# A change to a kernel

A Trainium2 kernel in raw Bass. Each change is traced through the code before it is run; then its result is given, and at the end why.

## The inputs

From the reference program:

~~~python
kernel_name = 'mk_adaln_d1_jaxref_r8_4765b1'
~~~

The reference program's inputs, by name, type and shape:

~~~text
L0_attn_hidden_states: float32 [8, 256, 256]
L0_attn_Wq: float32 [256, 32, 64]
L0_attn_bq: float32 [32, 64]
L0_attn_Wk: float32 [256, 8, 64]
L0_attn_bk: float32 [8, 64]
L0_attn_Wv: float32 [256, 8, 64]
L0_attn_bv: float32 [8, 64]
L0_attn_Wo: float32 [32, 64, 256]
L0_attn_bo: float32 [256]
L0_attn_sinks: float32 [32]
L0_ffn_gate_w: float32 [256, 64]
L0_ffn_bias: float32 [64]
L0_ffn_w_gate: float32 [64, 256, 96]
L0_ffn_w_up: float32 [64, 256, 96]
L0_ffn_w_down: float32 [64, 96, 256]
L0_ffn_ws_gate: float32 [256, 96]
L0_ffn_ws_up: float32 [256, 96]
L0_ffn_ws_down: float32 [96, 256]
L0_c: float32 [8, 256]
L0_wmod: float32 [256, 1536]
~~~

## The kernel

This version passes the check below. Parts that the changes do not touch are left out, as marked.

~~~python
from contextlib import ExitStack
import numpy as np
import concourse.bass as bass
from concourse import mybir
F32, F32R, BF16, U32, I32 = (mybir.dt.float32, mybir.dt.float32r, mybir.dt.bfloat16,
                             mybir.dt.uint32, mybir.dt.int32)
ALU = mybir.AluOpType
ACT = mybir.ActivationFunctionType
AX = mybir.AxisListType
P = 128
B, S, M = 8, 256, 256
H, HKV, D = 32, 8, 64
R = H // HKV
NT = S // P
KM = M // P
QW = R * D
RW = QW + D
GW = RW + D
# ... lines 19 to 21 left out
E, K, F = 64, 6, 96
G, KG = 8, 4
CAP = 2 * (2 * 128 * K // E)
SLOTS = E * CAP
ROUTE_SCALE = 2.5
BIG = 1.0e30
NX = E + 2 * F
SEED = 0x5F3759DF
assert HKV == 8 and NT == 2 and KM == 2 and R == 4
class Tickets:
    def __init__(self):
# ... lines 33 to 38 left out
        self.section("second", round_units(1))
        at = self.seq
        self.section("mid", round_units("mid"))
        n = self.seq - at
        assert n % 2 == 0
        self.per = n // 2
# ... lines 45 to 51 stand in the diff
            self.seq += 1
            self.count[bank] += 1
            self.table[section, name] = bank, self.count[bank]
    def use(self, section, name, b):
        bank, v = self.table[section, name]
        if section == "mid":
            return bank, v + (b - 2) * self.per, v + (b - 2) * self.per - 1
        return bank, v, v - 1 if v > 1 else None
AHEAD = 2
MID_ROUNDS = B - 3
NG_ALL = B * HKV
# ... lines 63 to 69 stand in the diff
    ffn = b is not None and b != 0
    names = []
    if exists(n - 2):
        names.append(f"AT{tag}")
    if exists(n - 1):
# ... lines 75 to 77 left out
    if ffn and tag in MID_AT:
        names.append(MID_AT[tag])
    if b is not None and b != B - 1 and tag == NORM_AT:
        names.append("H")
    if exists(n + 1):
        names.append(f"KT{tag}")
    if ffn and tag in END_AT:
        names.append(END_AT[tag])
    return names
def round_units(b):
    names = []
    for l in range(HKV):
        names += step_units(NG_ALL // 2 if b == "mid" else b * HKV + AHEAD + l, l, b)
    return names
def build(nc, t):
    xbuf = nc.dram_tensor("expert_rows_in", [SLOTS, M], F32, kind="Internal").ap()
    ybuf = nc.dram_tensor("expert_rows_out", [SLOTS, M], F32, kind="Internal").ap()
    mod_dram = nc.dram_tensor("modulation", [B, 6, M], F32, kind="Internal").ap()
    with ExitStack() as ctx:
        def sb(name, shape, dt=F32, c=ctx):
            return c.enter_context(nc.sbuf_tensor(name, shape, dt))
        x = sb("x", [P, B * NT, M])
# ... lines 100 to 117 stand in the diff
                ident_r=sa("ident_r", [P, P], F32R), ident_b=sa("ident_b", [P, P], BF16),
                ones_b=sa("ones_b", [P, P], BF16), tri_b=sa("tri_b", [P, P], BF16),
                mask_b=sa("mask_b", [P, NT, P], BF16),
                sink=sa("sink", [P, HKV, R]), neg_sink=sa("neg_sink", [P, HKV, R]),
                w_router=sa("w_router", [P, KM, NX]), w_sdown=sa("w_sdown", [F, M]),
                r_bias=sa("r_bias", [P, E]), slot_base=sa("slot_base", [P, E]),
                mean=sa("mean", [P, B * NT]), rstd=sa("rstd", [P, B * NT]),
                nmr=sa("nmr", [P, B * NT]),
            )
            late = {n: c.enter_context(nc.semaphore(n)) for n in ("wo_in", "zero_out", "ffn_in", "first_mod_in")}
            zero = sa("zero", [P, M])
            k["mod_a"] = sa("mod_a", [P, 2, M])
            setup(nc, t, k, late, zero, xbuf, mod_dram)
            attention(nc, t, k, w, late, xbuf, mod_dram)
        experts(nc, t, w, x, ident, slot_index, slot_weight, xbuf, ybuf, mod_dram)
def split(dve_or_pool, hi, lo, full):
    return dve_or_pool.tensor_tensor(lo, full, hi.bitcast(F32), ALU.subtract)
def wait_alone(eng, semaphore, value, met):
    if not isinstance(value, int):
        value = eng.to_reg(value)
    eng.wait_ge(met, 1)
    eng.wait_ge(semaphore, value)
def setup(nc, t, k, late, zero, xbuf, mod_dram):
    with ExitStack() as c:
        def sb(name, shape, dt=F32):
            return c.enter_context(nc.sbuf_tensor(name, shape, dt))
        def sem(name):
            return c.enter_context(nc.semaphore(name))
        w_raw = sb("w_raw", [P, HKV, KM, GW])
# ... lines 147 to 163 left out
        small_in, x_in, mod_in = (sem(n) for n in ("small_in", "x_in", "mod_in"))
        w_in = [sem(f"w_in{g}") for g in range(HKV)]
        const_in, zeroed = sem("const_in"), sem("zeroed")
        cond_exp, cond_step, cond_turned, cond_copied = (sem(n) for n in ("cond_exp", "cond_step", "cond_turned", "cond_copied"))
        mod_done, mod_step, mod_out, hi_done, lo_done = (sem(n) for n in ("mod_done", "mod_step", "mod_out", "hi_done", "lo_done"))
        stat_step, std_done, eps_set, neg_done, idr_done = (sem(n) for n in ("stat_step", "std_done", "eps_set", "neg_done", "idr_done"))
# ... lines 170 to 173 left out
        def _(sp):
# ... lines 175 to 188 left out
            sp.dma_start(k["mod_a"][:], mod_dram[0:1, 0:2].to_broadcast((P, 2, M))).then_inc(late["first_mod_in"], 16)
# ... lines 190 to 199 left out
            sp.dma_start(xbuf.rearrange("(p n) m -> p n m", p=P),
                         zero[:].unsqueeze(1).to_broadcast((P, SLOTS // P, M))).then_inc(late["zero_out"], 16)
            sp.wait_ge(const_in, 16 * N_CONST)
        @block.gpsimd
        def _(pool):
            pool.memset(zero[:], 0.0).then_inc(zeroed, 1)
            for g in range(DVE_LO, HKV):
                pool.wait_ge(hi_done, g + 1)
                split(nc.gpsimd, k["w_hi"][:, :, g], k["w_lo"][:, :, g], w_raw[:, g]).then_inc(lo_done, 1)
        @block.scalar
        def _(act):
# ... lines 211 to 214 left out
            for g in range(HKV):
                act.wait_ge(w_in[g], 16)
                nc.scalar.activation(k["w_hi"][:, :, g], w_raw[:, g], ACT.Copy).then_inc(hi_done, 1)
# ... lines 218 to 221 left out
        def _(dve):
# ... lines 223 to 247 left out
            nc.vector.tensor_scalar(sign[:], gates, 0.0, 2.0, ALU.is_ge, ALU.mult).then_inc(mod_step, 1)
            nc.vector.scalar_tensor_tensor(size[:], gates, -1.0, gates, ALU.mult, ALU.max).then_inc(mod_step, 1)
# ... lines 250 to 253 left out
            nc.vector.tensor_tensor(gates, size[:], sign[:], ALU.mult).then_inc(mod_step, 2)
# ... lines 255 to 270 left out
            nc.vector.memset(k["ones_b"][:], 1.0).then_inc(idr_done, 1)
            for g in range(DVE_LO):
                dve.wait_ge(hi_done, g + 1)
                split(nc.vector, k["w_hi"][:, :, g], k["w_lo"][:, :, g], w_raw[:, g]).then_inc(lo_done, 1)
# ... lines 275 to 288 left out
def attention(nc, t, k, w, late, xbuf, mod_dram):
    x, ident = k["x"], k["ident"]
    tickets = Tickets()
    with ExitStack() as c:
        def sb(name, shape, dt=F32):
            return c.enter_context(nc.sbuf_tensor(name, shape, dt))
        def psum(name, shape):
            return c.enter_context(nc.psum_tensor(name, shape, F32))
        def sem(name):
            return c.enter_context(nc.semaphore(name))
# ... lines 299 to 319 left out
        mod_b = sb("mod_b", [P, 3, M])
# ... lines 321 to 327 left out
        h2 = sb("h2", [P, NT, M])
        h2_t = sb("h2_t", [P, KM, S])
        rs = sb("rs", [P, NT, NX])
        sg = sb("sg", [P, NT, E + F])
        hs = sb("hs", [P, NT, F])
        hs_t = sb("hs_t", [F, S])
# ... lines 334 to 347 left out
        weight = sb("weight", [P, NT, E])
        pos = sb("pos", [P, NT, E])
        valid = sb("valid", [P, NT, E])
        key = sb("key", [P, NT, E])
        ktop = sb("ktop", [P, NT, 8])
# ... lines 353 to 358 stand in the diff
        po = [psum(f"po{i}", [P, 512]) for i in range(NT)]
        op = psum("op", [P, NT, M])
        mod_a_in, mod_b_in, gate_a_in = sem("mod_a_in"), sem("mod_b_in"), sem("gate_a_in")
        preset, h_scaled, h_mult, h_ready, ht_hi_done, ht_ready = (
            sem(n) for n in ("preset", "h_scaled", "h_mult", "h_ready", "ht_hi_done", "ht_ready"))
        proj_done, proj_read, v_read, sin_done, cos_done, roped, qk_hi_done, qk_lo_done, key_again_done = (
            sem(n) for n in ("proj_done", "proj_read", "v_read", "sin_done", "cos_done", "roped", "qk_hi_done", "qk_lo_done", "key_again_done"))
        filled = [sem(f"filled{i}") for i in range(2)]
        drained = [sem(f"drained{i}") for i in range(2)]
        scores_done, row_max_done, neg_max_done, sink_arg_done, probs_done, sink_exp_done = (
            sem(n) for n in ("scores_done", "row_max_done", "neg_max_done", "sink_arg_done", "probs_done", "sink_exp_done"))
        pv_done, denom_done, heads_done, op_done = (sem(n) for n in ("pv_done", "denom_done", "heads_done", "op_done"))
        attn_read, attn_gated, x1_done, norm_step, seed_done, h2_scaled, h2_mult, h2_done = (
            sem(n) for n in ("attn_read", "attn_gated", "x1_done", "norm_step", "seed_done", "h2_scaled", "h2_mult", "h2_done"))
        sg_exp, rs_copied, sg_step, hs_step, shared_gated, x_done = (
# ... lines 374 to 379 stand in the diff
            for n in range(AHEAD):
                step("steps 0, 1", n, 0, n, None)
            for b, section in enumerate(("first", "second")):
                for l in range(HKV):
                    step(section, l, b, b * HKV + AHEAD + l, l)
            with eng.Fori(2, B - 1) as b:
                for l in range(HKV):
                    step("mid", l, b, b * HKV + AHEAD + l, l)
            for l in range(HKV):
                step("last", l, B - 1, (B - 1) * HKV + AHEAD + l, l)
            end()
        def n_par(l, n):
            return (n if l is None else l) % 2
        def group_of(l, n, lag):
            return (n if l is None else AHEAD + l) % HKV + lag & HKV - 1
        def batch_of(l, n, b, lag):
            return (n + lag) // HKV if l is None else b + (AHEAD + l + lag) // HKV
        def await_full(eng, section, name, b):
            bank, v, _ = tickets.use(section, name, b)
            eng.wait_ge(filled[bank], v)
            return bank
        def await_drained(eng, section, name, b):
            bank, v, _ = tickets.use(section, name, b)
# ... lines 403 to 408 stand in the diff
                sp.dma_start(mod_a[:], mod_dram[bass.ds(b, 1), 0:2].to_broadcast((P, 2, M))).then_inc(mod_a_in, 16)
            def load_gate(b):
                sp.dma_start(gate_a[:], mod_dram[bass.ds(b, 1), 2:3].to_broadcast((P, 1, M))).then_inc(gate_a_in, 16)
            def load_b(b):
                sp.dma_start(mod_b[:], mod_dram[bass.ds(b, 1), 3:6].to_broadcast((P, 3, M))).then_inc(mod_b_in, 16)
            def step(section, tag, b, n, l):
# ... lines 415 to 420 left out
                    load_gate(b)
                    if not isinstance(b, int) or b > 1:
                        sp.wait_ge(shared_gated, b - 1)
                    if section != "first":
                        load_b(b - 1)
# ... lines 426 to 436 stand in the diff
                pool.wait_ge(h_scaled, 2 * b + 2)
                if isinstance(b, int) and b == 0:
                    pool.wait_ge(late["first_mod_in"], 16)
                else:
                    pool.wait_ge(mod_a_in, 16 * b)
                nc.gpsimd.tensor_tensor(h_norm[:], h_norm[:], mod_a[:, 1:2].to_broadcast((P, NT, M)), ALU.mult)\
                    .then_inc(h_mult, 1)
                pool.wait_ge(h_mult, b + 1)
                nc.gpsimd.tensor_tensor(h_norm[:], h_norm[:], mod_a[:, 0:1].to_broadcast((P, NT, M)), ALU.add)\
                    .then_inc(h_ready, 2)
            def rope_cos(n, i):
# ... lines 448 to 450 left out
                nc.gpsimd.tensor_tensor(rope_a[:, i].rearrange("p (h d) -> p h d", d=D),
                                        qk_raw[:, i].rearrange("p (h d) -> p h d", d=D),
                                        k["cos"][:, i:i + 1].to_broadcast((P, R + 1, D)), ALU.mult).then_inc(cos_done, 1)
            def rope_add(n, i):
                pool.wait_ge(cos_done, 2 * n + i + 1)
                pool.wait_ge(sin_done, 2 * n + i + 1)
                nc.gpsimd.tensor_tensor(rope_a[:, i], rope_a[:, i], rope_b[:, i], ALU.add).then_inc(roped, 1)
# ... lines 458 to 462 left out
            def residual(b):
                pool.wait_ge(attn_read, b + 1)
                pool.wait_ge(gate_a_in, 16 * (b + 1))
                nc.gpsimd.tensor_tensor(attn[:], attn[:], gate_a[:].to_broadcast((P, NT, M)), ALU.mult)\
                    .then_inc(attn_gated, 1)
# ... lines 468 to 481 stand in the diff
                nc.gpsimd.tensor_tensor(hs[:], sg[:, :, E:], rs[:, :, E:E + F], ALU.mult).then_inc(hs_step, 1)
                pool.wait_ge(hs_step, 2 * b + 1)
                nc.gpsimd.tensor_tensor(hs[:], hs[:], rs[:, :, E + F:], ALU.mult).then_inc(hs_step, 1)
            def add_shared(b):
# ... lines 486 to 499 stand in the diff
                nxt = l is not None and section != "last"
                if exists(n + 2):
                    rope_cos(n + 2, 0)
                    rope_add(n + 2, 0)
                    rope_cos(n + 2, 1)
                    rope_lo(n + 2, n_par(l, n), 0)
                    rope_add(n + 2, 1)
                if ffn and l == 7:
                    scatter(b - 1, pairs[10:])
# ... lines 509 to 515 stand in the diff
                    shared_act(b - 1)
                if ffn and l == 5:
                    scatter(b - 1, pairs[:5])
                if ffn and l == 6:
                    scatter(b - 1, pairs[5:10])
                if l == 7:
                    residual(b)
                if ffn and l == 7:
                    add_shared(b - 1)
            def start():
                norm_modulate(0)
                for n in range(2):
                    for i in range(NT):
                        rope_cos(n, i)
# ... lines 530 to 540 stand in the diff
            def copy_out(section, name, b, dst, width=512, rows=P):
                bank = await_full(act, section, name, b)
                nc.scalar.activation(dst, tb[bank][0:rows, 0:width], ACT.Copy).then_inc(drained[bank], 1)
            def norm_scale(b):
                if not isinstance(b, int) or b > 0:
                    act.wait_ge(ht_ready, b)
                for i in range(NT):
                    nc.scalar.activation(h_norm[:, i], x[:, bass.ds(b * NT + i, 1)], ACT.Identity,
                                         bias=k["nmr"][:, bass.ds(b * NT + i, 1)],
                                         scale=k["rstd"][:, bass.ds(b * NT + i, 1)]).then_inc(h_scaled, 1)
            def ht_high(section, name, b, nb):
                bank = await_full(act, section, name, b)
                nc.scalar.activation(ht_hi[:].rearrange("p k s -> p (k s)"), tb[bank][:, :], ACT.Copy)\
# ... lines 554 to 564 left out
            def positions_out(section, b, fb):
                bank = await_full(act, section, "POS", b)
                if not isinstance(fb, int) or fb > 0:
                    act.wait_ge(index_done, fb)
                nc.scalar.activation(pos[:].rearrange("p i e -> p (i e)"), tb[bank][:, 0:NT * E], ACT.Copy)\
                    .then_inc(pos_copied, 1)
                act.wait_ge(pos_copied, fb + 1)
                act.sem_inc(drained[bank], 1)
# ... lines 573 to 580 left out
            def norm2_scale(b):
                act.wait_ge(norm_step, NORM_STEPS * (b + 1))
                if not isinstance(b, int) or b > 0:
                    act.wait_ge(scattered, 16 * NT * K * b)
                for i in range(NT):
                    nc.scalar.activation(h2[:, i], x[:, bass.ds(b * NT + i, 1)], ACT.Identity,
                                         bias=nmr2[:, i:i + 1], scale=y2[:, i:i + 1]).then_inc(h2_scaled, 1)
            def router_out(section, b, fb):
                bank = await_full(act, section, "RS", b)
                full = tb[bank][:, :].rearrange("p (i n) -> p i n", i=NT)
                nc.scalar.activation(sg[:], full[:, :, 0:E + F], ACT.Exp, scale=-1.0).then_inc(sg_exp, 1)
# ... lines 592 to 594 left out
            def step(section, tag, b, n, l):
# ... lines 596 to 634 left out
            def start():
                act.wait_ge(preset, 1)
                norm_scale(0)
                ht_high("start", "H", 0, 0)
                for n in range(2):
                    for i in range(NT):
                        qk_high(n, n, i)
                turn_q("start", ["Q0", "Q1"], 0, 0)
                copy_out("start", "KT", 0, k_t[:, 0])
            def end():
# ... lines 645 to 651 left out
        def _(dve):
            def copy_out(section, name, b, dst, width=512):
                bank = await_full(dve, section, name, b)
                nc.vector.tensor_copy(dst, tb[bank][:, 0:width]).then_inc(drained[bank], 1)
            def ht_low(section, name, b, nb):
                bank, v_, _ = tickets.use(section, name, b)
                dve.wait_ge(ht_hi_done, nb + 1)
                split(nc.vector, ht_hi[:].rearrange("p k s -> p (k s)"), ht_lo[:].rearrange("p k s -> p (k s)"),
                      tb[bank][:, :]).then_inc(ht_ready, 1)
                dve.wait_ge(ht_ready, nb + 1)
                dve.sem_inc(drained[bank], 1)
            def add_bias(n, g, quad, i):
                dve.wait_ge(proj_done, 2 * n + i + 1)
# ... lines 665 to 670 left out
            def rope_sin(n, i):
# ... lines 672 to 677 left out
                nc.vector.tensor_tensor(b2, q2, sn, ALU.mult).then_inc(sin_done, 1)
# ... lines 679 to 682 left out
            def negate_maxima(n, g, par, i):
                dve.wait_ge(row_max_done, 2 * (2 * n + i) + 2)
                nc.vector.scalar_tensor_tensor(neg_max[:, par, i], row_max[:, par, i], -1.0,
                                               k["neg_sink"][:, g], ALU.mult, ALU.min).then_inc(neg_max_done, 1)
# ... lines 687 to 691 left out
            def normalise(n, par, i):
# ... lines 693 to 701 left out
                nc.vector.tensor_tensor(heads[:, par, i].rearrange("p (h d) -> p h d", d=D), full[:, :, 0:D],
                                        d.to_broadcast((P, R, D)), ALU.mult).then_inc(heads_done, 1)
            def attention_out(b):
                dve.wait_ge(op_done, HKV * (b + 1))
# ... lines 706 to 711 left out
            class Chain:
                def __init__(self, semaphore, total):
                    self.semaphore, self.total, self.done = semaphore, total, 0
                def __call__(self, fb, *instructions):
                    for ins in instructions:
                        ins.then_inc(self.semaphore, 1)
                        self.done += 1
                    wait_apart(dve, self.semaphore, self.total * fb + self.done)
# ... lines 720 to 723 left out
            def norm2_stats(b):
                dve.wait_ge(x1_done, b + 1)
                if not isinstance(b, int) or b > 0:
                    dve.wait_ge(h2_scaled, 2 * b)
# ... lines 728 to 749 left out
            def release_rs(section, b, fb):
                bank, _, _ = tickets.use(section, "RS", b)
                dve.wait_ge(rs_copied, fb + 1)
                dve.sem_inc(drained[bank], 1)
# ... lines 754 to 764 left out
            def route_candidates(fb):
# ... lines 766 to 768 left out
                pick(fb, nc.vector.tensor_tensor(each(cand), each(cand), gneg[:].unsqueeze(3).to_broadcast(full), ALU.add))
            def route_experts(fb):
                pick(fb, *[nc.vector.max(etop[:, i], cand[:, i]) for i in two])
                pick(fb, nc.vector.memset(etop[:, :, K:], -BIG))
                pick(fb, *[nc.vector.match_replace(erep[:, i], etop[:, i], cand[:, i], -2.0 * BIG) for i in two])
                pick(fb, nc.vector.tensor_tensor(erep[:], erep[:], cand[:], ALU.not_equal))
                pick(fb, nc.vector.tensor_tensor(each(sel), each(erep), gmask[:].unsqueeze(3).to_broadcast(full), ALU.mult))
                dve.sem_inc(sel_done, 1)
            def route_weights(fb):
                pick(fb, nc.vector.tensor_tensor(weight[:], sg[:, :, 0:E], sel[:], ALU.mult))
                pick(fb, nc.vector.tensor_reduce(wsum[:], weight[:], AX.X, ALU.add))
                pick(fb, nc.vector.reciprocal(wsum[:], wsum[:]))
                pick(fb, nc.vector.scalar_tensor_tensor(weight[:], weight[:], ROUTE_SCALE,
                                                        wsum[:].unsqueeze(2).to_broadcast((P, NT, E)), ALU.mult, ALU.mult))
            def route_slots(fb):
                dve.wait_ge(pos_copied, fb + 1)
                pick(fb, nc.vector.scalar_tensor_tensor(valid[:], pos[:], float(CAP), sel[:], ALU.is_lt, ALU.mult),
                     nc.vector.tensor_tensor(key[:], pos[:], k["slot_base"][:].unsqueeze(1).to_broadcast((P, NT, E)), ALU.add),
                     nc.vector.tensor_tensor(taken[:], taken[:], sel[:, 0], ALU.add))
                pick(fb, nc.vector.tensor_tensor(key[:], key[:], valid[:], ALU.mult),
                     nc.vector.tensor_tensor(weight[:], weight[:], valid[:], ALU.mult),
                     nc.vector.tensor_tensor(taken[:], taken[:], sel[:, 1], ALU.add))
                pick(fb, *[nc.vector.max(ktop[:, i], key[:, i]) for i in two])
            def route_index(fb):
                if not isinstance(fb, int) or fb > 0:
                    dve.wait_ge(scattered, 16 * NT * K * fb)
                pick(fb, nc.vector.tensor_scalar(kmiss[:], ktop[:], 0.0, 1.0e6, ALU.is_equal, ALU.mult))
                pick(fb, nc.vector.scalar_tensor_tensor(kmiss[:], ktop[:], -1.0, kmiss[:], ALU.add, ALU.add))
# ... lines 797 to 802 stand in the diff
                                                 ktop[:, i, 0:K].unsqueeze(2).to_broadcast(wide), ALU.is_equal))
                pick(fb, nc.vector.tensor_tensor(match[:], match[:], weight[:, i:i + 1].to_broadcast(wide), ALU.mult))
                pick(fb, nc.vector.tensor_reduce(k["slot_weight"][:, bass.ds(fb * NT + i, 1)], match[:].unsqueeze(1),
                                                 AX.X, ALU.add))
            def shared_out(section, b, fb):
                bank = await_full(dve, section, "SD", b)
                if not isinstance(fb, int) or fb > 0:
                    dve.wait_ge(x_done, fb)
                nc.vector.tensor_tensor(shared[:], tb[bank][:, :].rearrange("p (i m) -> p i m", i=NT),
                                        mod_b[:, 2:3].to_broadcast((P, NT, M)), ALU.mult).then_inc(shared_gated, 1)
                dve.wait_ge(shared_gated, fb + 1)
                dve.sem_inc(drained[bank], 1)
            def ffn_part(section, b, l, at):
                fb = b - 1
                if (l, at) == (0, 0):
# ... lines 818 to 820 left out
                if (l, at) == (0, 1):
                    norm2_newton(fb)
                if (l, at) == (0, 2):
                    norm2_newton(fb)
                    norm2_shift(fb)
                if (l, at) == (2, 1):
                    sigmoid_scores(fb)
                    release_rs(section, b, fb)
                if (l, at) == (2, 2):
# ... lines 830 to 846 left out
            def step(section, tag, b, n, l):
# ... lines 848 to 883 left out
            def start():
                nc.vector.memset(v[:, :, :, D:D + 1], 1.0)
                nc.vector.memset(taken[:], 0.0)
                nc.vector.memset(gscore[:, :, G:], -BIG).then_inc(preset, 1)
                ht_low("start", "H", 0, 0)
                for n in range(2):
                    for i in range(NT):
                        add_bias(n, n, n, i)
                        rope_sin(n, i)
            def end():
                fb = B - 1
                norm2_stats(fb)
                norm2_guess(fb)
# ... lines 897 to 902 stand in the diff
                route_bests(fb)
# ... lines 904 to 915 stand in the diff
            def claim(section, name, b):
                bank, _, before = tickets.use(section, name, b)
                if before is not None:
                    pe.wait_ge(drained[bank], before)
                return bank
            def turn_norm(section, name, b, nb):
                pe.wait_ge(h_ready, 2 * nb + 2)
                bank = claim(section, name, b)
                for m in range(KM):
                    for i in range(NT):
                        last = nc.tensor.transpose(tb[bank][:, m * S + i * P:m * S + (i + 1) * P],
                                                   h_norm[:, i, m * P:(m + 1) * P], ident[:])
                last.then_inc(filled[bank], 1)
            def project(nb, n, g, i):
# ... lines 930 to 934 left out
                terms = [(a, w, m) for m in range(KM) for a, w in
                         ((ht_hi, k["w_hi"]), (ht_hi, k["w_lo"]), (ht_lo, k["w_hi"]))]
                for j, (a, w, m) in enumerate(terms):
                    last = nc.tensor.matmul(pj[:, 0:GW], a[:, m, rows], w[:, m, g],
                                            start=(j == 0), stop=(j == len(terms) - 1))
                last.then_inc(proj_done, 1)
            def turn_q(section, name, b, n, par, i):
                pe.wait_ge(qk_lo_done, 2 * n + i + 1)
                bank = claim(section, name, b)
# ... lines 944 to 947 left out
                last.then_inc(filled[bank], 1)
            def turn_k(section, name, b, n, par):
# ... lines 950 to 956 left out
                last.then_inc(filled[bank], 1)
# ... lines 958 to 973 left out
            def turn_probs(section, name, b, n, par, h):
# ... lines 975 to 981 left out
                last.then_inc(filled[bank], 1)
# ... lines 983 to 994 left out
            def turn_heads(section, name, b, n, par):
# ... lines 996 to 1001 left out
                last.then_inc(filled[bank], 1)
# ... lines 1003 to 1015 left out
            def turn_norm2(section, b, fb):
                pe.wait_ge(h2_done, fb + 1)
# ... lines 1018 to 1022 left out
                last.then_inc(filled[bank], 1)
            def router(section, b):
                await_drained(pe, section, "H2T", b)
# ... lines 1026 to 1032 left out
                last.then_inc(filled[bank], 1)
            def turn_shared(section, b, fb):
# ... lines 1035 to 1038 left out
                last.then_inc(filled[bank], 1)
            def positions(section, b, fb):
# ... lines 1041 to 1045 left out
                    last = nc.tensor.matmul(out, k["ones_b"][:], taken[:], start=False, stop=(i == 0))
                    if i == 1:
                        last = nc.tensor.matmul(out, k["ones_b"][:], sel[:, 0], start=False, stop=True)
                last.then_inc(filled[bank], 1)
            def shared_down(section, b):
                await_drained(pe, section, "HST", b)
                bank = claim(section, "SD", b)
                for i in range(NT):
                    last = nc.tensor.matmul(tb[bank][:, i * M:(i + 1) * M], hs_t[:, i * P:(i + 1) * P],
                                            k["w_sdown"][:], start=True, stop=True)
                last.then_inc(filled[bank], 1)
            def step(section, tag, b, n, l):
# ... lines 1058 to 1095 left out
                if ffn and l == 5:
                    shared_down(section, b)
# ... lines 1098 to 1108 left out
            def start():
                pe.wait_ge(preset, 1)
                turn_norm("start", "H", 0, 0)
                for n in range(2):
                    for i in range(NT):
                        project(0, n, n, i)
                for i in range(NT):
                    turn_q("start", f"Q{i}", 0, 0, 0, i)
                turn_k("start", "KT", 0, 0, 0)
                for name in ("Q1", "KT"):
                    await_drained(pe, "start", name, 0)
            def end():
# ... lines 1121 to 1128 stand in the diff
    + (3 + 3 + NT) + (1 + 1 + 2) + 3 * NT
CHUNK = 4
CS = CHUNK * CAP
RING = 4
# ... lines 1133 to 1142 stand in the diff
        sp.dma_start(w["gate_up"][r][:, u], t[name].rearrange("e (p k) f -> p e (k f)", k=KM)[:, e])\
            .then_inc(w["gate_up_in"][r], 16)
def load_down(sp, t, w, a, r):
    sp.dma_start(w["down"][r][:], t["w_down"].rearrange("e f m -> f e m")[:, bass.ds(a * CHUNK, CHUNK)])\
        .then_inc(w["down_in"][r], 16)
def experts(nc, t, w, x, ident, slot_index, slot_weight, xbuf, ybuf, mod_dram):
    with ExitStack() as c:
        def sb(name, shape, dt=F32):
# ... lines 1151 to 1167 stand in the diff
        n_arrivals = sb("n_arrivals", [1, B // 2, 2], I32)
        gathered = sb("gathered", [P, 2, NT, K, M])
        index = sb("index", [P, 2, NT, 8], U32)
        wts = sb("wts", [P, 2, NT, K])
        total = sb("total", [P, 2, NT, M])
        gate = sb("gate", [P, B, M])
        result = sb("result", [P, 2, NT, M])
        pt, pg, ph, pd = ([c.enter_context(nc.psum_tensor(f"{n}{i}", [P, 512], F32)) for i in range(2)]
                          for n in ("pt", "pg", "ph", "pd"))
        rows_in = [sem(f"rows_in{i}") for i in range(RING)]
        turned, turned_out, hidden_done, exp_done, act_step, hid_done, hid_turned, hid_t_done, down_done = (
            sem(n) for n in ("turned", "turned_out", "hidden_done", "exp_done", "act_step", "hid_done", "hid_turned",
                             "hid_t_done", "down_done"))
        out_done, padded, stored = sem("out_done"), sem("padded"), [sem(f"stored{i}") for i in range(2)]
        flagged, counted, count_step = sem("flagged"), sem("counted"), sem("count_step")
        gate_in, cleared, picked, sum_step, result_done = (
            sem(n) for n in ("gate_in", "cleared", "picked", "sum_step", "result_done"))
        gathered_in, written, summed = ([sem(f"{n}{i}") for i in range(2)] for n in ("gathered_in", "written", "summed"))
        block = c.enter_context(nc.Block())
        y_rows = ybuf.rearrange("(e two s) m -> two s e m", two=2, s=CAP)
        x_rows = xbuf.rearrange("(a h s) m -> s a h m", h=2, s=HALF)
        def chunks(eng, step):
            for r in range(RING):
                step(r, r)
            with eng.Fori(1, NCHUNK // RING - 1) as i:
                for r in range(RING):
                    step(i * RING + r, r)
            for r in range(RING):
                step(NCHUNK - RING + r, r)
# ... lines 1197 to 1201 left out
        def _(sp):
            def load_rows(a, r):
                sp.dma_start(rows[:, r], x_rows[:, bass.ds(a, 1)]).then_inc(rows_in[r], 16)
            def refill(a, r):
                if exists(a + RING):
                    sp.wait_ge(turned, a + 1)
                    load_rows(a + RING, r)
                    sp.wait_ge(hidden_done, a + 1)
                    load_gate_up(sp, t, w, a + RING, r)
                if not is_first(a, 2) and exists(a - 2 + RING):
                    sp.wait_ge(down_done, a - 1)
# ... lines 1213 to 1221 stand in the diff
            with sp.Fori(0, B // 2) as i:
                for par in range(2):
                    b = i * 2 + par
                    sp.wait_ge(result_done, b + 1)
                    sp.dma_start(out[:, bass.ds(b * NT, NT)], result[:, par]).then_inc(written[par], 16)
# ... lines 1227 to 1229 left out
        def _(pe):
            pe.wait_ge(flagged, 2)
            nc.tensor.matmul(pd[1][0:1, 0:B * NT * K], ones[:], has_slot[:].rearrange("p n k -> p (n k)"),
                             start=True, stop=True).then_inc(counted, 1)
            def loads(a, r):
                return a // RING + 1 if isinstance(a, int) else (a - r) // RING + 1
            def turn_rows(a, r):
# ... lines 1237 to 1239 left out
                for m in range(KM):
                    for h in range(2):
                        src = rows[:, r, h].rearrange("s (p k) -> s k p", k=KM)[:, m]
# ... lines 1243 to 1245 left out
            def gate_up(a, r):
                par = r % 2
                pe.wait_ge(w["gate_up_in"][r], 32 * loads(a, r))
# ... lines 1249 to 1272 left out
            def down(a, r):
                par = r % 2
                pe.wait_ge(w["down_in"][r], 16 * loads(a, r))
# ... lines 1276 to 1286 left out
            def step(a, r):
# ... lines 1288 to 1303 left out
        def _(act):
            def rows_out(a, r):
# ... lines 1306 to 1308 left out
                nc.scalar.activation(rows_t[:, r % 2, :, 0:CS],
                                     pt[r % 2][:, 0:KM * CS].rearrange("p (k s) -> p k s", k=KM), ACT.Copy).then_inc(turned_out, 1)
# ... lines 1311 to 1322 left out
            def out(a, r):
# ... lines 1324 to 1330 left out
                pairs = bass.ds(a * (CHUNK // 2), CHUNK // 2)
# ... lines 1332 to 1334 left out
            def step(a, r):
# ... lines 1336 to 1349 left out
        def _(dve):
            nc.vector.memset(rows_t[:, :, :, CS:], 0.0).then_inc(padded, 1)
            nc.vector.memset(ones[:], 1.0).then_inc(flagged, 1)
            nc.vector.tensor_scalar(has_slot[:], slot_index[:, :, 0:K], float(SLOTS), None, ALU.is_lt).then_inc(flagged, 1)
            dve.wait_ge(counted, 1)
            nc.vector.tensor_scalar(any_slot[:].rearrange("o n k -> o (n k)"), pd[1][0:1, 0:B * NT * K], 0.0, None,
                                    ALU.is_gt).then_inc(count_step, 1)
            dve.wait_ge(count_step, 1)
            nc.vector.tensor_reduce(n_gathers[:], any_slot[:], AX.X, ALU.add).then_inc(count_step, 1)
# ... lines 1359 to 1362 left out
            nc.vector.tensor_reduce(arrived[:].rearrange("o i p -> o (i p)"),
                                    n_gathers[:].rearrange("o (b n) -> o b n", n=NT), AX.X, ALU.add).then_inc(count_step, 1)
            for i in range(1, B // 2):
                dve.wait_ge(count_step, 4 + i)
                nc.vector.tensor_tensor(arrived[:, i], arrived[:, i], arrived[:, i - 1], ALU.add).then_inc(count_step, 1)
# ... lines 1368 to 1370 left out
            def hidden(a, r):
# ... lines 1372 to 1378 left out
                nc.vector.tensor_tensor(ex[:, par], ex[:, par], both[:, :, 0], ALU.mult).then_inc(act_step, 1)
# ... lines 1380 to 1382 left out
                nc.vector.tensor_tensor(hid[:, par], ex[:, par], both[:, :, 1], ALU.mult).then_inc(hid_done, 1)
            def step(a, r):
# ... lines 1385 to 1391 left out
            def combine(b, par, i):
                nc.vector.tensor_copy(wts[:, par], slot_weight[:, bass.ds(b * NT, NT)]).then_inc(sum_step, 1)
# ... lines 1394 to 1405 left out
                dve.wait_ge(sum_step, STEPS * b + 1 + NT * K)
                dve.sem_inc(summed[par], 1)
                nc.vector.tensor_tensor(total[:, par], total[:, par], gate[:, bass.ds(b, 1)].to_broadcast((P, NT, M)),
                                        ALU.mult).then_inc(sum_step, 1)
# ... lines 1410 to 1420 left out
        def _(pool):
# ... lines 1422 to 1426 left out
            def gather_rows(par, n, j):
                nc.gpsimd.indirect_dma_start(
                    gathered[:, par, n, j], None, ybuf,
                    bass.IndirectOffsetOnAxis(ap=index[:, par, n, j:j + 1], axis=0),
                    bounds_check=SLOTS - 1, oob_is_err=False).then_inc(gathered_in[par], 16)
            def gather(b, par, i):
                if not isinstance(i, int):
                    pool.wait_ge(summed[par], i)
                nc.gpsimd.tensor_copy(index[:, par], slot_index[:, bass.ds(b * NT, NT)]).then_inc(picked, 1)
# ... lines 1436 to 1493 left out
~~~

## The check

Each version is built for the chip and then run in the instruction-level simulator with its race detector on. The run must end, and the outputs must be finite and agree with the reference within bounds. A version can fail by a data race, a semaphore race, a deadlock, NaN or inf, wrong values, a read of memory that it has not written, or a refusal by the build. The simulator fills memory that was never written with NaN and refuses most reads of bytes that still belong to an earlier tile. The race detector takes semaphore waits and drains, with what follows from them, as order. Queue order serves between TensorE's matmuls and transposes, except in the row-tile case below; on another engine it does not order a compute instruction's write after an earlier compute instruction's read, whatever the distance. It also counts as data races, when nothing orders them, two engines on one PSUM bank and 32-partition quadrant, reads included; two matmuls from different row tiles of one tiling mode into one bank and quadrant; and two Pool instructions in which different Q7 cores both read or both write the same 16 partitions, the cores being counted from each operand's start partition. A wait on an engine's compute instruction covers its earlier compute instructions. Most reads of SBUF or PSUM bytes last written under another tensor's name are refused, padding included.

## Change 1, to the kernel above

~~~diff
--- before.py
+++ after.py
@@ -45,7 +45,7 @@
         self.seq += (MID_ROUNDS - 1) * n
         self.count = [c + (MID_ROUNDS - 1) * self.per for c in self.count]
         self.section("last", round_units(B - 1))
-        self.section("end", FFN_UNITS)
+        self.section("end", ["H2T", "RS", "HST", "SD", "POS", "COUNT"])
     def section(self, section, names):
         for name in names:
             bank = self.seq % 2
@@ -63,7 +63,6 @@
 NORM_AT = 3
 MID_AT = {2: "RS", 4: "POS", 5: "SD"}
 END_AT = {1: "H2T", 3: "HST"}
-FFN_UNITS = ["H2T", "RS", "HST", "POS", "SD"]
 def exists(n):
     return not isinstance(n, int) or 0 <= n < NG_ALL
 def step_units(n, tag, b):
@@ -100,18 +99,16 @@
         ident = sb("ident", [P, P])
         slot_index = sb("slot_index", [P, B * NT, 8], U32)
         slot_weight = sb("slot_weight", [P, B * NT, K])
-        w = dict(
-            gate_up=[], down=[],
-            gate_up_in=[ctx.enter_context(nc.semaphore(f"gate_up_in{i}")) for i in range(RING)],
-            down_in=[ctx.enter_context(nc.semaphore(f"down_in{i}")) for i in range(RING)])
-        for r in range(PREFETCHED):
-            place_weights(sb, w, r)
+        base = nc.sbuf_base
+        w_hi = sb("w_hi", [P, KM, HKV, GW], F32R)
+        w_lo = sb("w_lo", [P, KM, HKV, GW], F32R)
+        w = expert_weights(nc, ctx, base, nc.sbuf_base)
         with ExitStack() as c:
             def sa(name, shape, dt=F32):
                 return sb(name, shape, dt, c)
             k = dict(
                 x=x, ident=ident, slot_index=slot_index, slot_weight=slot_weight,
-                w_hi=sa("w_hi", [P, KM, HKV, GW], F32R), w_lo=sa("w_lo", [P, KM, HKV, GW], F32R),
+                w_hi=w_hi, w_lo=w_lo,
                 wo=sa("wo", [P, H * D // P, M]),
                 bias=sa("bias", [P, HKV, GW]), bo=sa("bo", [P, M]),
                 cos=sa("cos", [P, NT, D]), sin=sa("sin", [P, NT, D]),
@@ -353,6 +350,10 @@
         match = sb("match", [P, K, E])
         kmiss = sb("kmiss", [P, NT, 8])
         scatter_index = sb("scatter_index", [P, NT, 8], U32)
+        has_slot = sb("has_slot", [P, NT, K], BF16)
+        any_slot = sb("any_slot", [1, NT, K])
+        counts_f = sb("counts_f", [1, NT])
+        n_scatters = sb("n_scatters", [1, NT], I32)
         pj = psum("pj", [P, 512])
         tb = [psum(f"tb{i}", [P, 512]) for i in range(2)]
         sc = [psum(f"sc{i}", [P, 2, S]) for i in range(2)]
@@ -374,6 +375,7 @@
             sem(n) for n in ("sg_exp", "rs_copied", "sg_step", "hs_step", "shared_gated", "x_done"))
         route_step, sel_done, pos_copied, scattered, index_done = (
             sem(n) for n in ("route_step", "sel_done", "pos_copied", "scattered", "index_done"))
+        slots_flagged, scatters_counted = sem("slots_flagged"), sem("scatters_counted")
         block = c.enter_context(nc.Block())
         def rounds(eng, step, start, end):
             start()
@@ -403,6 +405,12 @@
             eng.wait_ge(drained[bank], v)
         def wait_apart(eng, semaphore, value):
             wait_alone(eng, semaphore, value, preset)
+        def norm2_modulate(eng, b):
+            eng.wait_ge(h2_scaled, 2 * b + 2)
+            eng.wait_ge(mod_b_in, 16 * (b + 1))
+            eng.tensor_tensor(h2[:], h2[:], mod_b[:, 1:2].to_broadcast((P, NT, M)), ALU.mult).then_inc(h2_mult, 1)
+            eng.wait_ge(h2_mult, b + 1)
+            eng.tensor_tensor(h2[:], h2[:], mod_b[:, 0:1].to_broadcast((P, NT, M)), ALU.add).then_inc(h2_done, 1)
         @block.sync
         def _(sp):
             def load_a(b):
@@ -426,11 +434,11 @@
             def end():
                 sp.wait_ge(shared_gated, B - 1)
                 load_b(B - 1)
-            def start():
-                for r in range(PREFETCHED):
+                sp.wait_ge(proj_done, NT * NG_ALL)
+                for r in range(RING):
                     load_gate_up(sp, t, w, r, r)
                     load_down(sp, t, w, r, r)
-            rounds(sp, step, start, end)
+            rounds(sp, step, lambda: None, end)
         @block.gpsimd
         def _(pool):
             def norm_modulate(b):
@@ -468,14 +476,6 @@
                 wait_apart(pool, attn_gated, b + 1)
                 xb = x[:, bass.ds(b * NT, NT)]
                 nc.gpsimd.tensor_tensor(xb, xb, attn[:], ALU.add).then_inc(x1_done, 1)
-            def norm2_modulate(b):
-                pool.wait_ge(h2_scaled, 2 * b + 2)
-                pool.wait_ge(mod_b_in, 16 * (b + 1))
-                nc.gpsimd.tensor_tensor(h2[:], h2[:], mod_b[:, 1:2].to_broadcast((P, NT, M)), ALU.mult)\
-                    .then_inc(h2_mult, 1)
-                pool.wait_ge(h2_mult, b + 1)
-                nc.gpsimd.tensor_tensor(h2[:], h2[:], mod_b[:, 0:1].to_broadcast((P, NT, M)), ALU.add)\
-                    .then_inc(h2_done, 1)
             def shared_act(b):
                 pool.wait_ge(sg_step, 3 * b + 3)
                 pool.wait_ge(rs_copied, b + 1)
@@ -486,14 +486,16 @@
                 wait_apart(pool, shared_gated, b + 1)
                 xb = x[:, bass.ds(b * NT, NT)]
                 nc.gpsimd.tensor_tensor(xb, xb, shared[:], ALU.add).then_inc(x_done, 1)
+            def scatter_rows(i, j):
+                nc.gpsimd.indirect_dma_start(
+                    xbuf, bass.IndirectOffsetOnAxis(ap=scatter_index[:, i, j:j + 1], axis=0),
+                    h2[:, i], None, bounds_check=SLOTS - 1, oob_is_err=False).then_inc(scattered, 16)
             def scatter(b, pairs):
                 wait_apart(pool, index_done, b + 1)
                 if isinstance(b, int) and b == 0 and pairs[0] == (0, 0):
                     pool.wait_ge(late["zero_out"], 16)
                 for i, j in pairs:
-                    nc.gpsimd.indirect_dma_start(
-                        xbuf, bass.IndirectOffsetOnAxis(ap=scatter_index[:, i, j:j + 1], axis=0),
-                        h2[:, i], None, bounds_check=SLOTS - 1, oob_is_err=False).then_inc(scattered, 16)
+                    scatter_rows(i, j)
             pairs = [(i, j) for i in range(NT) for j in range(K)]
             def step(section, tag, b, n, l):
                 ffn = l is not None and section != "first"
@@ -509,7 +511,7 @@
                 if exists(n + 2):
                     rope_lo(n + 2, n_par(l, n), 1)
                 if ffn and l == 1:
-                    norm2_modulate(b - 1)
+                    norm2_modulate(pool, b - 1)
                 if nxt and l == 2:
                     norm_modulate(b + 1)
                 if ffn and l == 3:
@@ -530,11 +532,14 @@
                         rope_add(n, i)
                         rope_lo(n, n, i)
             def end():
-                norm2_modulate(B - 1)
                 shared_act(B - 1)
-                scatter(B - 1, pairs)
+                pool.wait_ge(scatters_counted, 3)
+                counts = [pool.value_load(n_scatters[0:1, i:i + 1], min_val=0, max_val=K) for i in range(NT)]
+                for i, j in pairs:
+                    with pool.If(counts[i] > j):
+                        scatter_rows(i, j)
                 add_shared(B - 1)
-                pool.wait_ge(scattered, 16 * NT * K * B)
+                pool.wait_ge(scattered, 16 * (NT * K * (B - 1) + counts[0] + counts[1]))
             rounds(pool, step, start, end)
         @block.scalar
         def _(act):
@@ -797,6 +802,16 @@
                 pick(fb, nc.vector.tensor_copy(scatter_index[:], kmiss[:]),
                      nc.vector.tensor_copy(k["slot_index"][:, bass.ds(fb * NT, NT)], kmiss[:]))
                 dve.sem_inc(index_done, 1)
+            def count_scatters():
+                nc.vector.tensor_scalar(has_slot[:], kmiss[:, :, 0:K], float(SLOTS), None, ALU.is_lt).then_inc(slots_flagged, 1)
+                bank = await_full(dve, "end", "COUNT", 0)
+                nc.vector.tensor_scalar(any_slot[:], tb[bank][0:1, 0:NT * K].rearrange("o (i k) -> o i k", i=NT), 0.0, None,
+                                        ALU.is_gt).then_inc(scatters_counted, 1)
+                dve.wait_ge(scatters_counted, 1)
+                dve.sem_inc(drained[bank], 1)
+                nc.vector.tensor_reduce(counts_f[:], any_slot[:], AX.X, ALU.add).then_inc(scatters_counted, 1)
+                dve.wait_ge(scatters_counted, 2)
+                nc.vector.tensor_copy(n_scatters[:], counts_f[:]).then_inc(scatters_counted, 1)
             def route_match(fb, i):
                 wide = (P, K, E)
                 pick(fb, nc.vector.tensor_tensor(match[:], key[:, i:i + 1].to_broadcast(wide),
@@ -897,6 +912,7 @@
                 for _ in range(3):
                     norm2_newton(fb)
                 norm2_shift(fb)
+                norm2_modulate(dve, fb)
                 sigmoid_scores(fb)
                 release_rs("end", 0, fb)
                 sigmoid_gate(fb)
@@ -904,12 +920,13 @@
                 route_groups(fb)
                 route_candidates(fb)
                 route_experts(fb)
+                shared_out("end", 0, fb)
                 route_weights(fb)
                 route_slots(fb)
                 route_index(fb)
+                count_scatters()
                 for i in two:
                     route_match(fb, i)
-                shared_out("end", 0, fb)
             rounds(dve, step, start, end)
         @block.tensor
         def _(pe):
@@ -1121,8 +1138,12 @@
                 turn_norm2("end", 0, B - 1)
                 router("end", 0)
                 turn_shared("end", 0, B - 1)
+                shared_down("end", 0)
                 positions("end", 0, B - 1)
-                shared_down("end", 0)
+                pe.wait_ge(slots_flagged, 1)
+                bank = claim("end", "COUNT", 0)
+                nc.tensor.matmul(tb[bank][0:1, 0:NT * K], k["ones_b"][:, 0:1], has_slot[:].rearrange("p i k -> p (i k)"),
+                                 start=True, stop=True).then_inc(filled[bank], 1)
             rounds(pe, step, start, end)
 NORM_STEPS = 2 * NT + 3 + 3 * 3 + 1
 ROUTE_STEPS = (1 + NT * G) + (1 + NT + 1 + NT) + (1 + 2 + 1) + (NT + 1 + NT + 1 + 1) + 4 \
@@ -1133,10 +1154,18 @@
 NCHUNK = E // CHUNK
 HALF = CS // 2
 PAIR_ROWS = P // 2
-PREFETCHED = 1
-def place_weights(sb, w, r):
-    w["gate_up"].append(sb(f"w_gate_up{r}", [P, 2, CHUNK, KM * F]))
-    w["down"].append(sb(f"w_down{r}", [F, CHUNK, M]))
+def expert_weights(nc, ctx, base, end):
+    w = dict(gate_up=[], down=[],
+             gate_up_in=[ctx.enter_context(nc.semaphore(f"gate_up_in{i}")) for i in range(RING)],
+             down_in=[ctx.enter_context(nc.semaphore(f"down_in{i}")) for i in range(RING)])
+    at = base
+    for r in range(RING):
+        w["gate_up"].append(nc.alloc_sbuf_tensor_at(f"w_gate_up{r}", [P, 2, CHUNK, KM * F], F32, offset=at))
+        at += 2 * CHUNK * KM * F * 4
+        w["down"].append(nc.alloc_sbuf_tensor_at(f"w_down{r}", [F, CHUNK, M], F32, offset=at))
+        at += CHUNK * M * 4
+    assert at <= end
+    return w
 def load_gate_up(sp, t, w, a, r):
     e = bass.ds(a * CHUNK, CHUNK)
     for u, name in enumerate(("w_gate", "w_up")):
@@ -1151,17 +1180,15 @@
             return c.enter_context(nc.sbuf_tensor(name, shape, dt))
         def sem(name):
             return c.enter_context(nc.semaphore(name))
-        for r in range(PREFETCHED, RING):
-            place_weights(sb, w, r)
         rows = sb("rows", [HALF, RING, 2, M])
         rows_t = sb("rows_t", [P, 2, KM, CS + PAIR_ROWS - CAP])
         ex = sb("ex", [P, 2, CHUNK // 2, F])
         hid = sb("hid", [P, 2, CHUNK // 2, F])
         hid_t = sb("hid_t", [F, 2, CHUNK // 2, P])
         out_rows = sb("out_rows", [P, 2, CHUNK // 2, M])
-        has_slot = sb("has_slot", [P, B * NT, K], BF16)
+        has_slot = sb("all_has_slot", [P, B * NT, K], BF16)
         ones = sb("ones", [P, 1], BF16)
-        any_slot = sb("any_slot", [1, B * NT, K])
+        any_slot = sb("all_any_slot", [1, B * NT, K])
         n_gathers = sb("n_gathers", [1, B * NT])
         n_gathers_i = sb("n_gathers_i", [1, B * NT], I32)
         arrived = sb("arrived", [1, B // 2, 2])
@@ -1213,9 +1240,6 @@
                     load_down(sp, t, w, a - 2 + RING, (r - 2) % RING)
             for r in range(RING):
                 load_rows(r, r)
-                if r >= PREFETCHED:
-                    load_gate_up(sp, t, w, r, r)
-                    load_down(sp, t, w, r, r)
             sp.dma_start(gate[:], mod_dram[:, 5].unsqueeze(0).to_broadcast((P, B, M))).then_inc(gate_in, 16)
             chunks(sp, refill)
             out = t["out"].rearrange("(t p) m -> p t m", p=P)
~~~

### Trace

1. Hunks in order.
 - The Tickets section "end" becomes H2T, RS, HST, SD, POS, COUNT, and `FFN_UNITS` goes.
 - `w_hi`/`w_lo` move to the outer context; `expert_weights` lays `w_gate_up{r}`/`w_down{r}` over their bytes.
 - New SBUF `has_slot`, `any_slot`, `counts_f`, `n_scatters`; new semaphores `slots_flagged`, `scatters_counted`.
 - `norm2_modulate(eng, b)` is shared; Pool runs it in the loop, DVE in the end.
 - SP drops its start loads and loads all four weight slots in `end` after `proj_done`.
 - Pool's end scatters under `If(counts[i] > j)` and waits on a computed `scattered` value.
 - DVE gains `count_scatters` and moves `shared_out` forward; PE moves `shared_down` before `positions` and adds the COUNT matmul.
 - `experts` drops its own first weight loads and renames two tensors.

2. Overlay size. GW = 256+64+64 = 384. `w_hi` takes 2·8·384·4 = 24576 bytes per partition, and the pair 49152. A weight slot takes 2·4·2·96·4 = 6144 plus 4·256·4 = 4096, so 10240; four take 40960, inside `assert at <= end`. During attention the 10240 bytes of the old slot 0 disappear and the new tiles are tiny. During `experts` the reservation rises from 40960 to 49152, with all attention tiles gone; growth is small.

3. Can a weight DMA overwrite `w_hi` while a matmul still reads it? `project` ends with `last.then_inc(proj_done, 1)`, once per (n, i); the consumers' `2 * n + i + 1` gives a final count of 2·63+1+1 = 128. SP waits for `NT * NG_ALL` = 2·64 = 128, which only the last projection's last matmul can supply, and a wait on that covers earlier PE work. The `split` reads and the ACT writes of these bytes belong to `setup`, and their products feed those matmuls. The overlay is ordered.

4. Are the new names written before being read? Both `w_gate`/`w_up` halves land with 32 increments on `gate_up_in[r]`, and `down` with 16. PE waits `32 * loads(a, r)` and `16 * loads(a, r)`, with loads = 1 for the first ring. Removing the `r >= PREFETCHED` loads leaves exactly one first load per slot, because `end` runs r = 0..3. Refills wait on `hidden_done` and `down_done` as before.

5. Can SP's new wait block something? `load_b(B - 1)` is issued before it, and `proj_done` needs nothing later from SP. It closes.

6. Ticket order. Let H2T take bank s: RS s+1, HST s, SD s+1, POS s, COUNT s+1. PE issues turn_norm2, router, turn_shared, shared_down, positions, COUNT, the same order. SD claims after RS is drained by `release_rs`; POS after HST is drained; COUNT after SD is drained by `shared_out`. Each bank therefore passes from its reader to PE through `drained`, so no bank conflict follows.

7. Does the moved `shared_out` deadlock DVE? It waits for SD, which needs HST drained, hence `turn_shared`, hence Pool's `shared_act(7)`, which waits for `sg_step` 24 and `rs_copied` 8. DVE has already issued `sigmoid_gate` and `release_rs`. The `x_done` wait is 7, from Pool's `add_shared(6)` in the last round. `positions` needs `sel_done`, raised in `route_experts` before `shared_out`. PE then runs positions, `route_slots` gets `pos_copied`, and `slots_flagged` releases COUNT. No cycle remains. ACT's end lines are left out; its printed units need only the copies in H2T, RS, HST, POS order, unaffected by SD's place.

8. `norm2_modulate(dve, 7)`. ACT's h2 writes are covered by `h2_scaled` ≥ 16; `mod_b_in` ≥ 128 matches eight loads (0..7). The second instruction waits `h2_mult` ≥ 8, a genuine same-engine read-after-write wait: the Trainium skill's Vector engine page says the DRAIN alone does not make such a read safe, and here the wait is present. Both SBUF inputs start at partition 0, which is legal.

9. Two engines now increment `h2_mult` and `h2_done`. Could DVE's eighth increment meet a wait for 7? ACT's `norm2_scale(7)` waits `scattered` ≥ 16·12·7 = 1344, and the scatters of batch 6 follow `index_done` 7, which follows the router and PE's wait on `h2_done` 7, itself after Pool's `h2_mult` wait. DVE follows `h2_scaled`. Every increment is ordered with the older waits.

10. With `norm2_modulate` gone from Pool's end, does `shared_act(7)` overwrite `hs` too early? It waits `rs_copied` ≥ 8, which comes from ACT after RS was filled by PE, after `turn_shared(6)`. That orders the old read.

11. `wait_apart(pool, index_done, …)` is also gone from the end. Pool instead waits `scatters_counted` ≥ 3. DVE reaches that after `pick(...)` in `route_index` has waited for the `scatter_index` copies, and after its own h2 writes, which `h2_done` led into the router. The `zero_out` wait was only for b = 0.

12. `count_scatters`. `kmiss` is settled by the earlier pick waits. `has_slot` is BF16 [128, 2, 6]; ones column [128, 1] by [128, 12] gives [1, 12] in `tb[bank][0:1, 0:12]`, start=True. DVE waits for full, then for `scatters_counted` 1 before the reduce and before draining, 2 before the copy to I32. Each dependence has its wait, and one PSUM input per instruction is legal.

13. Does skipping lose a row? `ktop` comes from `max`, sorted down, with invalid keys at 0 turned into about 1e6, beyond SLOTS = 2·24·64 = 3072. Valid columns therefore form a prefix in every partition, and so does the any-partition flag. For count 4, j = 0..3 run and 4, 5 hold only out-of-range indices, which `bounds_check` dropped anyway. Values agree.

14. Final wait: previous batches give 12·7 = 84 scatters; with counts 4 and 3 the issued total is 91, and the wait is 16·91. It equals what was issued, so it neither hangs nor passes early.

15. Duplicate names are avoided by `all_has_slot` and `all_any_slot`. `alloc_sbuf_tensor_at`, `nc.sbuf_base` and the If are builder calls with nothing printed against them.

16. The riskiest new access is the expert weight DMA over `w_hi`/`w_lo`, closed by `sp.wait_ge(proj_done, NT * NG_ALL)`. The next is the conditional scatter, closed by `pool.wait_ge(scatters_counted, 3)`. No fault survives, so the forecast is a pass.

Verdict before the run: it passes the check (chance of passing: 84 in 100).

### Result

The version passed the check.

## Why change 1 passed

A near version deadlocked:

~~~text
DeadlockException: Deadlock detected!
simulate(): machine quiescent with 8 timeline(s) still parked — deadlock:
  Core 0: DVE waits for PE, PE waits for DVE.
  The program has branches, so an instruction said to be still to come may never run.
  Core 0: DVE is stuck at I-5100 (TensorScalarPtr, kernel.py:808): filled0 (Sem157) is 280 and must be >= 281. PE I-9228 (Matmult, kernel.py:1145) would add 1, but PE is stuck at it.
  Core 0: PE is stuck at I-9228 (Matmult, kernel.py:1145): drained0 (Sem159) is 279 and must be >= 280. DVE I-5102 (EventSemaphore, just before kernel.py:812) would add 1, but comes 1 instruction after I-5100, where DVE is stuck; 1 more instruction would add to it.
[cut]
~~~

From that version to this one:

~~~diff
--- before.py
+++ after.py
@@ -921,9 +921,9 @@
                 route_candidates(fb)
                 route_experts(fb)
+                shared_out("end", 0, fb)
                 route_weights(fb)
                 route_slots(fb)
                 route_index(fb)
                 count_scatters()
-                shared_out("end", 0, fb)
                 for i in two:
                     route_match(fb, i)
~~~

The easiest place to break was the DVE order in `end()`. Section "end" alternates banks, so SD and COUNT share one. In `claim`, PE waits `pe.wait_ge(drained[bank], before)`, so the COUNT matmul needs SD drained. The line that drains SD is `dve.sem_inc(drained[bank], 1)` in `shared_out`, and the DVE runs its stream in order.

`shared_out("end", 0, fb)` stands before `count_scatters()`, so SD is drained before the DVE waits in `await_full(dve, "end", "COUNT", 0)`.

The near version had `shared_out` after `count_scatters()`. Its message shows both ends: DVE I-5100 needs filled0 at 281 and it is 280; PE I-9228 needs drained0 at 280 and it is 279. SD was filled and not drained. The I-5102 it names is likely COUNT's own drain, after the stuck I-5100; the "1 more instruction" is likely that of `shared_out`.

The deciding rule comes from the code: a ticket is claimed only when the bank's previous ticket is drained. `shared_out` itself waits for SD, which PE issues before `positions` and before the COUNT claim, so the move makes no new cycle.

On a chip. No chip run of this version is shown, and a pass in the simulator leaves that open.

The trace in hindsight. The forecast was right. Step 6 decided it: it gives SD and COUNT bank s+1 and says COUNT is claimed "after SD is drained by `shared_out`"; step 7 follows the moved `shared_out` and finds no cycle, which the pass confirms. 

Recounted and holding: 128 for `proj_done`, 1344, 3072, and 84 + 7 = 91 with its example counts. Step 13 takes "sorted down" from the behaviour of `max`, which no printed line states; the pass agrees with it for these inputs, though the counts of the run are not shown. Steps 7 and 10 lean on ACT lines left out. Step 16 ranks the weight DMA as the riskiest access, while the near version broke at the order of `shared_out` and `count_scatters`.

To carry over. When a ticket is added to a ring of two PSUM banks, check who drains the ticket two places earlier, which holds the same bank: if it is the engine that waits for the new ticket to be filled, that drain must come first in its own order.
